# A change to a kernel

A Trainium2 kernel in raw Bass. Each change is traced through the code before it is run; then its result is given, and at the end why.

## The inputs

From the reference program:

~~~python
kernel_name = 'mk_adaln_d1_jaxref_r8_377d10'
_drawn_inputs = setup_inputs
def setup_inputs(seed: int=0):
    np.random.seed(seed)
    _w = jnp.asarray
    def _L0_attn_setup():
        import jax, jax.numpy as jnp
        import numpy as np
        B, T, C = (4, 512, 128)
        key = jax.random.key(seed)
        x = jax.random.normal(key, (B, T, C), dtype=jnp.float32)
        return {'x': x}
    _L0_attn_in = _L0_attn_setup()
    def _L0_ffn_setup():
        import jax, jax.numpy as jnp
        import numpy as np
        B, SEQ, D, E, F = (4, 128, 128, 8, 512)
        CAPACITY = 2
        key = jax.random.key(seed)
        ks = jax.random.split(key, 8)
        x = jax.random.normal(ks[0], (B, SEQ, D), jnp.float32)
        gate_weight = jax.random.normal(ks[1], (E, D), jnp.float32) * 0.006
        W1 = jax.random.normal(ks[2], (E, D, F), jnp.float32) * (1.0 / np.sqrt(D))
        b1 = jnp.zeros((E, F), jnp.float32)
        W2 = jax.random.normal(ks[3], (E, F, D), jnp.float32) * (1.0 / np.sqrt(F))
        b2 = jnp.zeros((E, D), jnp.float32)
        Ws1 = jax.random.normal(ks[4], (D, F), jnp.float32) * (1.0 / np.sqrt(D))
        bs1 = jnp.zeros((F,), jnp.float32)
        Ws2 = jax.random.normal(ks[5], (F, D), jnp.float32) * (1.0 / np.sqrt(F))
        bs2 = jnp.zeros((D,), jnp.float32)
        return {'x': x, 'gate_weight': gate_weight, 'W1': W1, 'b1': b1, 'W2': W2, 'b2': b2, 'Ws1': Ws1, 'bs1': bs1, 'Ws2': Ws2, 'bs2': bs2}
    _L0_ffn_in = _L0_ffn_setup()
    _L0_c = _w((lambda *s: np.random.randn(*s).astype(np.float32) * 0.05)(2, 128))
    _L0_wmod = _w((lambda *s: np.random.randn(*s).astype(np.float32) * 0.05)(128, 6 * 128) * 128 ** (-0.5))
    _d = {'L0_attn_x': _L0_attn_in['x'], 'L0_ffn_gate_weight': _L0_ffn_in['gate_weight'], 'L0_ffn_W1': _L0_ffn_in['W1'], 'L0_ffn_b1': _L0_ffn_in['b1'], 'L0_ffn_W2': _L0_ffn_in['W2'], 'L0_ffn_b2': _L0_ffn_in['b2'], 'L0_ffn_Ws1': _L0_ffn_in['Ws1'], 'L0_ffn_bs1': _L0_ffn_in['bs1'], 'L0_ffn_Ws2': _L0_ffn_in['Ws2'], 'L0_ffn_bs2': _L0_ffn_in['bs2'], 'L0_c': _L0_c, 'L0_wmod': _L0_wmod}
    _x0 = _d['L0_attn_x']
    _d['L0_attn_x'] = jax.random.normal(jax.random.fold_in(jax.random.key(seed), 1), (2, 2048, 128), dtype=_x0.dtype)
    del _x0
    return _d
def setup_inputs(seed=0):
    import zlib
    import numpy as np
    out = dict(_drawn_inputs(seed))
    spreads = {'L0_ffn_b1': (0.0, 2.0),
     'L0_ffn_b2': (0.0, 0.8),
     'L0_ffn_bs1': (0.0, 0.515),
     'L0_ffn_bs2': (0.0, 0.34)}
    factors = {}
    for name, (base, spread) in spreads.items():
        noise = np.random.default_rng([zlib.crc32(name.encode()), seed]).standard_normal(out[name].shape)
        drawn = base * np.exp(spread * noise) if base else spread * noise
        out[name] = jnp.asarray(drawn.astype(out[name].dtype))
    for name, factor in factors.items():
        out[name] = (out[name] * factor).astype(out[name].dtype)
    return out
~~~

## The kernel

This version passes the check below. Parts that the changes do not touch are left out, as marked.

~~~python
from contextlib import ExitStack
import numpy as np
import concourse.bass as bass
from concourse import mybir
ALU = mybir.AluOpType
ACT = mybir.ActivationFunctionType
F32 = mybir.dt.float32
F32R = mybir.dt.float32r
I32 = mybir.dt.int32
U32 = mybir.dt.uint32
F16 = mybir.dt.float16
AX_X = mybir.AxisListType.X
P = 128
D = 128
F = 512
E = 8
NC = F // P
S = 4096
SEQ = 2048
BLK = 512
NB = S // BLK
# ... lines 22 to 38 stand in the diff
XT_STEP = max(UNIT0 + NC * NB - 1 - TIE0, 7)
UNIT1 = TIE0 + XT_STEP + 1
GS0 = NC * NB
# ... lines 42 to 54 stand in the diff
    if UNIT1 <= s < UNIT1 + NC * NU:
# ... lines 56 to 62 stand in the diff
    def give(what, sem, value):
        free.append((uses[what][0], (sem, value)))
    for what, sem, value in (("cols", "v_cols", 1), ("mod", "v_mod", 1), ("gbc", "v_gbc", 1)):
# ... lines 66 to 102 stand in the diff
        elif s == TIE0 + 3:
            take("cum")
            give("cum", "v_dq", 1)
        elif s == TIE0 + 4:
            take("dq")
            give("dq", "a_dq", 1)
            uses["free"] = [mark for k, mark in free if k != 1 and mark]
            free = [f for f in free if f[0] == 1]
    uses["free1"] = [mark for k, mark in free if k == 1 and mark]
    return uses
def adaln_moe(nc, x, gw, w1, b1, w2, b2, ws1, bs1, ws2, bs2, c_in, wmod, consts, ucon, icon, inv, out):
    rows_dram = nc.dram_tensor("rows_scratch", [S + NPAD, ROW], F32, kind="Internal").ap()
    with ExitStack() as ctx:
        def sb(name, shape, dt=F32):
            return ctx.enter_context(nc.sbuf_tensor(name, shape, dt))
        def ps(name):
            return ctx.enter_context(nc.psum_tensor(name, [P, BLK], F32))
        M = {n: ctx.enter_context(nc.semaphore("s_" + n)) for n in SEMS}
# ... lines 121 to 127 stand in the diff
        OUT = sb("OUT", [P, 2, NT, P])
        HT = OUT
        R1 = sb("R1", [P, 8192])
# ... lines 131 to 137 stand in the diff
        ON16 = sb("ON16", [P, P], F16)
        TI = sb("TI", [P, 4], I32)
        IDENT, TRI, ONES = CST[:, 0:P], CST[:, P:2 * P], CST[:, 2 * P:3 * P]
        XG = R1[:, 0:XR * NT * ROW].rearrange("p (k t c) -> p k t c", k=XR, t=NT)
        YE = R1[:, 5280:6304].rearrange("p (k s) -> p k s", k=2)
        YO = R1[:, 6304:7328].rearrange("p (k t c) -> p k t c", k=2, t=NT)
        WS = sb("WS", [P, 2 * F])
        X = R1[:, 0:1536].rearrange("p (k t c) -> p k t c", k=3, t=NT)
        XN = R1[:, 1536:2560].rearrange("p (k t c) -> p k t c", k=2, t=NT)
# ... lines 147 to 153 stand in the diff
        H2F = R1[:, 7680:8192]
        TK = R1[:, 6272:7808].rearrange("p (k s) -> p k s", k=6)
        SC, EX, GT, EQ, CUMX, RK = (TK[:, i, :] for i in range(6))
        SEL = EX
        GBC = sb("GBC", [P, 2, D])
        UC = sb("UC", [P, NU + E + NT * NU + NT])
        IC = sb("IC", [P, BLK + 2], F16)
        UIOTA, E8 = UC[:, 0:NU], UC[:, NU:NU + E]
        SIG = UC[:, NU + E:NU + E + NT * NU]
        PADR = UC[:, NU + E + NT * NU:NU + E + NT * NU + NT]
        IOTA, DT = IC[:, 0:BLK], IC[:, BLK:BLK + 2]
        CMP = R1[:, 7808:7808 + NU * E].rearrange("p (u e) -> p u e", u=NU)
        OH = R1[:, 8000:8000 + NU * E].rearrange("p (u e) -> p u e", u=NU)
        EX8 = sb("EX8", [P, 6, E])
        EIDF = sb("EIDF", [P, NU])
        EIDI = sb("EIDI", [P, NU], I32)
        USED = sb("USED", [P, 1], I32)
        UTI = sb("UTI", [P, 2, E], I32)
        IDXB = sb("IDXB", [P, NU, NT], U32)
        STC = sb("STC", [P, 2])
        DQ = sb("DQ", [P, 2, P], F16)
        HM = INV[:, :, :].rearrange("p k s -> p (k s)").bitcast(F16).rearrange("p (k c s) -> p k c s", k=2, c=2)
        CNB = sb("CNB", [P, 4, NT])
        GJ = sb("GJ", [P, P])
        CB1, CB2 = sb("CB1", [P, 2, NC]), sb("CB2", [P, 3, 1])
        GTM, GT4 = sb("GTM", [P, NT, E]), sb("GT4", [P, 2, NT])
        SCT = R1[:, 5888:6144]
        RED = sb("RED", [P, 3, NB * NT])
        UB = [ps("U0"), ps("U1")]
# ... lines 183 to 189 stand in the diff
        SGN = SM[:, 14:18].rearrange("p (h k) -> p h k", h=2)
        MX = SM[:, 18:22].rearrange("p (h k) -> p h k", h=2)
        GG = SM[:, 22:26].rearrange("p (h k) -> p h k", h=2)
        OP = SM[:, 26:30].rearrange("p (h k) -> p h k", h=2)
# ... lines 194 to 198 left out
        ST = SM[:, 64:112].rearrange("p (k t s) -> p k t s", k=2, t=NT)
        MV = SM[:, 112:128].rearrange("p (k t s) -> p k t s", k=2, t=NT)
# ... lines 201 to 203 left out
        B1, B2, GWC = COL[:, 0:36], COL[:, 36:45], COL[:, 47:55]
        C1, SB2, GBV = OP[:, 1, :], MODv[:, 1, 0:2], GG[:, 1, :]
        LGv = LG[:, 0:256].rearrange("p (t e) -> p t e", e=E)
        EXv = EX.rearrange("p (t e) -> p t e", e=E)
        SCv = SC.rearrange("p (e t) -> p e t", e=E)
        T_I, C_I, M_I = TI[:, 0:1], TI[:, 1:2], TI[:, 2:3]
        NE, UT, UE, OFF = (EX8[:, i, :] for i in range(4))
        OUTF = OUT[:, :, :, :].rearrange("p k t c -> p (k t c)")
        BANK = bank_table()
# ... lines 213 to 219 stand in the diff
            return w[:, F + c * P:F + (c + 1) * P]
        def sync(eng):
            eng.dma_start(CST[:, :], consts).then_inc(M["ld_cst"], 16)
            eng.dma_start(UC[:, :], ucon).then_inc(M["ld_uc"], 16)
            eng.dma_start(IC[:, :], icon).then_inc(M["ld_uc"], 16)
            def load_x(b):
                if b >= 3:
                    eng.wait_ge(M["pe_t2"], b - 2)
                src = x[b * BLK:(b + 1) * BLK, :].rearrange("(t p) c -> p t c", p=P)
                eng.dma_start(X[:, b % 3, :, :], src).then_inc(M[f"ld_x{b % 3}"], 16)
            used = None
            def load_unit(v):
                k = v % WR
                with when(eng, v, used):
                    eng.wait_ge(M["v_eid"], 4)
                    if v >= WR:
                        eng.wait_ge(M["pe_up"], NC * (NB + v - WR) + NC)
                        eng.wait_ge(M["pe_dn"], NC * (NB + v - WR) + NC)
# ... lines 238 to 243 left out
            def load_inv(b):
                if b >= 2:
                    eng.wait_ge(M["v_mt"], b - 1)
# ... lines 247 to 256 left out
            eng.wait_ge(M["v_gbc"], 1)
            for n in range(2):
                eng.dma_start(rows_dram[n * S // 2:(n + 1) * S // 2, D + E:ROW].rearrange("(t p) c -> p t c", p=P),
                              GBC[:, n, :].unsqueeze(1).to_broadcast([P, S // 2 // P, D])).then_inc(M["st_gb"], 16)
            eng.wait_ge(M["v_zero"], 1)
            eng.dma_start(out[S:S + NPAD, :].rearrange("(t p) c -> p t c", p=P), OUT[:, 0, :, :]).then_inc(M["st_z"], 16)
            for t in range(NT):
                eng.dma_start(rows_dram[S + t * P:S + (t + 1) * P, :], OUTF[:, 0:ROW]).then_inc(M["st_z"], 16)
            for s in range(NSTEP):
                for b in range(NB):
                    if s - 4 * b == 3 and b + 3 < NB:
# ... lines 268 to 274 stand in the diff
                if s == TOPK_SLOT + 1:
                    eng.wait_ge(M["g_sct"], 1)
                    eng.dma_start(rows_dram[0:S, D:D + E].rearrange("(t p) e -> p t e", p=P),
                                  SCT.rearrange("p (t e) -> p t e", e=E)).then_inc(M["st_sc"], 16)
# ... lines 279 to 287 stand in the diff
                    eng.wait_ge(M["v_used"], 1)
                    used = eng.value_load(USED[0:1, 0:1], min_val=UMIN, max_val=NU)
                v, c = (s - UNIT1) // NC, (s - UNIT1) % NC
                if v >= 1 and c == 0 and v + WR - 1 < NU:
                    load_unit(v + WR - 1)
        def scalar(eng):
            b1r = b1.rearrange("e (c p) -> (e c) p", p=P)
            for dst, src in ((ROWS[0:32, :], b1r), (ROWS[32:36, :], bs1.rearrange("(c p) -> c p", p=P)),
                             (ROWS[36:44, :], b2), (ROWS[44:45, :], bs2.rearrange("(a p) -> a p", a=1)),
                             (ROWS[45:47, :], c_in), (ROWS[47:55, :], gw)):
                eng.dma_start(dst, src).then_inc(M["ld_rows"], 16)
            eng.dma_start(WMOD, wmod).then_inc(M["ld_wmod"], 16)
            eng.wait_ge(M["v_cols"], 1)
            eng.activation(SIL, COL[:, 45:47], ACT.Silu).then_inc(M["a_sil"], 1)
            used = None
            def gelu(g):
                u, c = g // NC, g % NC
                bias = B1[:, E * NC + c:E * NC + c + 1] if u < NB else CB1[:, (u - NB) % 2, c:c + 1]
                eng.wait_ge(M["pe_up"], g + 1)
                if g >= RING:
                    eng.wait_ge(M["pe_dn"], g - RING + 1)
                if u >= NB:
                    eng.wait_ge(M["v_cb1"], u - NB + 1)
# ... lines 311 to 323 stand in the diff
                    T4 = HB[BANK["t4", b][0]]
                    eng.wait_ge(M["pe_t4"], b + 1)
                    if b:
                        eng.wait_ge(M["v_h2l"], b)
                        eng.wait_ge(M["a_h2"], b)
                        eng.wait_ge(M["pe_t6"], b - 1)
# ... lines 330 to 340 stand in the diff
                        eng.wait_ge(M[f"st_ht{b % 2}"], 16 * (b // 2))
                    else:
# ... lines 343 to 372 stand in the diff
                    eng.wait_ge(M["pe_xt"], v + 1)
                    if v >= 2:
                        eng.wait_ge(M["pe_up"], NC * (NB + v - 2) + NC)
                    eng.activation(XT[:, k, :], RB[0][:, :], ACT.Copy).then_inc(M["a_xh"], 1)
            def ye(v):
                u = NB + v
                with when(eng, v, used):
                    eng.wait_ge(M["pe_dn"], NC * u + NC)
# ... lines 381 to 383 left out
                    eng.activation(YE[:, v % 2, :], YB[u % 2][:, :], ACT.Identity,
                                   bias=CB2[:, v % 3, :]).then_inc(M["a_ye"], 1)
            eng.wait_ge(M["ld_ws"], 32)
            eng.activation(W1h[:, :], WS[:, 0:F], ACT.Copy).then_inc(M["a_w"], 1)
            for s in range(NSTEP):
                g = on_step(s)
                if g is not None:
                    with when(eng, g // NC - NB, used):
                        gelu(g)
                for b in range(NB):
                    if 0 <= s - 4 * b < HEAD_STEPS:
                        head(b, s - 4 * b)
                if s == TOPK_SLOT:
                    eng.wait_ge(M["v_sub"], 1)
                    eng.activation(EX, EX, ACT.Exp).then_inc(M["a_exp"], 1)
# ... lines 399 to 407 stand in the diff
                    eng.activation(DQ[:, :, :].rearrange("p k q -> p (k q)"), bank[:, 0:256],
                                   ACT.Copy).then_inc(M["a_dq"], 1)
                if s == TIE0 + XT_STEP:
                    eng.wait_ge(M["v_used"], 1)
# ... lines 412 to 420 left out
        def vector(eng):
            seq = {"v_tk": 0, "v_st": 0, "v_ds": 0, "v_ix": 0}
            def step(name, ins):
                ins.then_inc(M[name], 1)
                seq[name] += 1
# ... lines 426 to 435 stand in the diff
            eng.tensor_scalar(SGN, MODv[:, :, 4:6], 0.0, 2.0, ALU.is_ge, ALU.mult).then_inc(M["v_mod"], 1)
            eng.wait_ge(M["v_mod"], 2)
            eng.tensor_scalar(SGN, SGN, 1.0, None, ALU.subtract).then_inc(M["v_mod"], 1)
            eng.wait_ge(M["v_mod"], 3)
            eng.tensor_tensor(MX, SGN, MODv[:, :, 4:6], ALU.mult).then_inc(M["v_mod"], 1)
            eng.tensor_scalar(OP, MODv[:, :, 2:4], 1.0, None, ALU.add).then_inc(M["v_mod"], 1)
            eng.wait_ge(M["v_mod"], 5)
            eng.scalar_tensor_tensor(GG, MX, 0.25, SGN, ALU.max, ALU.mult).then_inc(M["v_mod"], 1)
            eng.wait_ge(M["v_mod"], 6)
            eng.tensor_tensor(CA, GG[:, 0, :], OP[:, 0, :], ALU.mult).then_inc(M["v_mod"], 1)
            eng.tensor_tensor(CB, GG[:, 0, :], MODv[:, 0, 0:2], ALU.mult).then_inc(M["v_mod"], 1)
            eng.tensor_scalar(GBS, GG[:, 1, :], B2[:, 8:9], None, ALU.mult).then_inc(M["v_mod"], 1)
            eng.wait_ge(M["ld_cst"], 16)
            for n in range(2):
                eng.tensor_scalar(TMP[:, 0, n * P:(n + 1) * P], IDENT, GG[:, 1, n:n + 1], None,
                                  ALU.mult).then_inc(M["v_gbd"], 1)
            eng.wait_ge(M["pe_gbc"], 1)
            eng.tensor_copy(GBC[:, :, :].rearrange("p n c -> p (n c)"),
                            HB[BANK["gbc"][0]][:, 0:2 * P]).then_inc(M["v_gbc"], 1)
            eng.memset(OUT[:, 0:2, :, :], 0.0).then_inc(M["v_zero"], 1)
            used = None
            eids = {}
            def stats(b, k, src, done):
                if b:
                    eng.wait_ge(M["v_ag2" if k else "v_ag1"], b)
                for t in range(NT):
                    n = step("v_st", eng.bn_stats(ST[:, k, t, :], src[:, t, :]))
                if b:
                    if k == 0:
                        eng.wait_ge(M["v_xn"], b)
                    eng.wait_ge(M["g_rs2" if k else "g_rs1"], b)
                eng.wait_ge(M["v_st"], n)
                for t in range(NT):
                    m = eng.bn_aggr(MV[:, k, t, :], ST[:, k, t, :])
                m.then_inc(M[done], 1)
            def head(b, h):
# ... lines 472 to 476 left out
                elif h == 2:
                    eng.wait_ge(M["g_rs1"], b + 1)
                    eng.wait_ge(M["v_ag1"], b + 1)
                    if b >= 2:
                        eng.wait_ge(M["pe_t1"], b - 1)
                    for t in range(NT):
                        m = eng.tensor_scalar(XN[:, b % 2, t, :], xs[:, t, :], MV[:, 0, t, 0:1], RS[:, 0, 0, t:t + 1],
                                              ALU.subtract, ALU.mult)
                    m.then_inc(M["v_xn"], 1)
                elif h == 4:
                    T1, T2 = HB[BANK["t1", b][0]], HB[BANK["t2", b][0]]
                    init = 0.0 if b % 4 == 0 else CT[:, (b - 1) % 2, BLK - 1:BLK]
                    eng.wait_ge(M["pe_t1"], b + 1)
                    eng.wait_ge(M["ld_cst"], 16)
                    if b:
                        eng.wait_ge(M["v_ct"], b)
                        eng.wait_ge(M["v_mt"], b)
                    eng.tensor_tensor_scan(CT[:, b % 2, :], ONES[:, 0:1].to_broadcast([P, BLK]), T1[:, :], init,
                                           ALU.mult, ALU.add).then_inc(M["v_ct"], 1)
                    eng.wait_ge(M["v_ct"], b + 1)
                    eng.wait_ge(M[f"ld_inv{b % 2}"], 16 * (b // 2 + 1))
# ... lines 498 to 503 stand in the diff
                    eng.wait_ge(M["pe_t2"], b + 1)
# ... lines 505 to 523 stand in the diff
                eng.wait_ge(M["a_exp"], 1)
                n = step("v_tk", eng.tensor_reduce(RED[:, 1, :], EXv, AX_X, ALU.add))
                eng.wait_ge(M["v_tk"], n)
                n = step("v_tk", eng.reciprocal(RED[:, 2, :], RED[:, 1, :]))
                eng.wait_ge(M["v_tk"], n)
                eng.tensor_tensor(SCv.rearrange("p e t -> p t e"), EXv,
                                  RED[:, 2, :].unsqueeze(2).to_broadcast([P, NB * NT, E]),
# ... lines 531 to 535 left out
            def count(i):
                eng.wait_ge(M["v_cand"], i + 1)
                eng.tensor_scalar(GT, SC, C_I.bitcast(F32), None, ALU.is_ge, ALU.add,
                                  accum_out=CNT[:, i % 2:i % 2 + 1]).then_inc(M["v_cnt"], 1)
            def bit(i):
                eng.wait_ge(M["pe_sum"], i + 1)
                eng.wait_ge(M["v_tk"], seq["v_tk"])
                n = step("v_tk", eng.tensor_scalar(M_I, LG[:, 256 + i % 2:257 + i % 2], float(TOPK),
# ... lines 544 to 551 left out
            def ties(s):
                TF = T_I.bitcast(F32)
                ones = ONES[:, 0:1].to_broadcast([P, 256])
                if s == 0:
                    eng.wait_ge(M["v_tk"], seq["v_tk"])
                    eng.wait_ge(M["v_cnt"], len(BITS))
                    eng.tensor_scalar(GT, SC, TF, None, ALU.is_gt, ALU.add,
                                      accum_out=CNT[:, 0:1]).then_inc(M["v_mask"], 1)
# ... lines 560 to 565 stand in the diff
                    eng.wait_ge(M["v_tie"], 1)
                    eng.tensor_tensor(RK, CUMX, bank[:, 256:512], ALU.subtract).then_inc(M["v_tie"], 1)
                    eng.wait_ge(M["v_tie"], 2)
                    eng.tensor_tensor(RK, RK, bank[:, 0:256], ALU.add).then_inc(M["v_tie"], 1)
                elif s == 2:
# ... lines 571 to 574 left out
                    eng.tensor_tensor(TIE[:, :], SEL, GT, ALU.add).then_inc(M["v_sel"], 1)
                elif s == 3:
                    bank = HB[BANK["cum"][0]]
                    TOT, CUM = bank[:, 0:256], bank[:, 256:512]
                    eng.wait_ge(M["pe_cum"], 1)
                    n = step("v_ds", eng.tensor_reduce(NE, TOT.rearrange("p (e t) -> p e t", e=E), AX_X, ALU.add))
                    eng.wait_ge(M["v_ds"], n)
                    c = step("v_ds", eng.tensor_tensor_scan(CUMX, ones, TOT, 0.0, ALU.mult, ALU.add))
                    n = step("v_ds", eng.tensor_scalar(UTI[:, 0, :], NE, 1.0, float(BLK - 1), ALU.mult, ALU.add))
# ... lines 584 to 604 left out
                    eng.tensor_tensor(EQ, GT, CUM, ALU.add).then_inc(M["v_dq"], 1)
                    eng.wait_ge(M["v_dq"], 1)
                    eng.tensor_tensor(CUMX[:, 1:256], EQ[:, 1:256], EQ[:, 0:255], ALU.subtract).then_inc(M["v_dq"], 1)
                    eng.tensor_copy(CUMX[:, 0:1], EQ[:, 0:1]).then_inc(M["v_dq"], 1)
                elif s == 4:
                    bank = HB[BANK["dq"][0]]
                    eng.wait_ge(M["pe_dq"], 1)
# ... lines 612 to 617 left out
                    eng.tensor_reduce(EIDF[:, :], CMP[:, :, :], AX_X, ALU.add).then_inc(M["v_eid"], 1)
# ... lines 619 to 643 left out
            def idx_count(v):
                bank = RB[2]
                c0, c1, c2, c3 = (CNB[:, i, :] for i in range(4))
                ix = 4 * v
                with when(eng, v, used):
# ... lines 649 to 651 left out
                    for s in range(NT):
# ... lines 653 to 655 left out
                        eng.tensor_scalar(GJ[:, :], bank[:, s * P:(s + 1) * P], SIG[:, i:i + 1], None, ALU.is_le,
                                          ALU.add, accum_out=c0[:, s:s + 1]).then_inc(M["v_ix"], 1)
                    eng.wait_ge(M["v_ix"], 6 * v + 4)
                    eng.tensor_tensor(c1, c0, LG[:, 0:NT], ALU.add).then_inc(M["v_gread"], 1)
                    eng.wait_ge(M["v_gread"], v + 1)
                    eng.tensor_tensor(c2, PADR, c1, ALU.subtract).then_inc(M["v_ix"], 1)
# ... lines 662 to 664 left out
                    eng.tensor_tensor(IDXB[:, v, :], c1, c3, ALU.add).then_inc(M["v_idx"], 1)
            def biases(v):
                k = v % 2
                with when(eng, v, used):
                    eng.wait_ge(M["v_eid"], 4)
                    if v >= 2:
                        eng.wait_ge(M["a_gelu"], NC * (NB + v - 2) + NC)
# ... lines 672 to 674 left out
                    if v >= 3:
                        eng.wait_ge(M["a_ye"], v - 2)
                    eng.tensor_copy(CB2[:, v % 3, :], B2[:, bass.ds(r, 1)]).then_inc(M["v_cb2"], 1)
            def yo(v):
                k, r = v % 2, v % XR
                with when(eng, v, used):
# ... lines 681 to 690 left out
                    eng.tensor_reduce(GT4[:, k, :], GTM[:, :, :], AX_X, ALU.add).then_inc(M["v_gt"], 1)
# ... lines 692 to 695 left out
                    for t in range(NT):
                        m = eng.scalar_tensor_tensor(YO[:, k, t, :], RB[1][:, t * P:(t + 1) * P], GT4[:, k, t:t + 1],
                                                     XG[:, r, t, D + E:ROW], ALU.mult, ALU.mult)
                    m.then_inc(M["v_yo"], 1)
            eng.wait_ge(M["a_w"], 1)
            eng.tensor_tensor(W1l[:, :], WS[:, 0:F], W1h[:, :].bitcast(F32), ALU.subtract).then_inc(M["v_wl"], 1)
            for s in range(NSTEP):
                for b in range(NB):
                    if 0 <= s - 4 * b < HEAD_STEPS:
                        head(b, s - 4 * b)
                if s == TOPK_SLOT:
                    softmax(0)
                if s == TOPK_SLOT + 1:
# ... lines 709 to 714 stand in the diff
                    bit(BIT_AT[2 * s + 1])
                if s == TIE0 + XT_STEP:
                    eng.wait_ge(M["v_used"], 1)
# ... lines 718 to 730 left out
        def gpsimd(eng):
            eng.wait_ge(M["ld_cst"], 16)
            eng.tensor_copy(TR16[:, :], TRI).then_inc(M["g_tr"], 1)
            eng.memset(ON16[:, :], 1.0).then_inc(M["g_tr"], 1)
            eng.memset(NHALF, -0.5).then_inc(M["g_half"], 1)
            used = None
            def rstd(b, k):
                eng.wait_ge(M["v_ag2" if k else "v_ag1"], b + 1)
                if k and b:
                    eng.wait_ge(M["a_xn2"], b)
                elif b:
                    eng.wait_ge(M["v_xn"], b)
                if b:
                    eng.wait_ge(M["g_rs2" if k else "g_rs1"], b)
                eng.tensor_scalar(VE[:, k, :], MV[:, k, :, 1], 1.0, EPS, ALU.mult, ALU.add).then_inc(M["g_ve2" if k else "g_ve1"], 1)
                if k:
                    eng.tensor_scalar(NM[:, k, :], MV[:, k, :, 0], -1.0, 0.0, ALU.mult, ALU.add).then_inc(M["g_nm"], 1)
                eng.wait_ge(M["g_ve2" if k else "g_ve1"], b + 1)
                eng.wait_ge(M["g_half"], 1)
                if not k:
                    eng.tensor_tensor(RS[:, k, 0, :], VE[:, k, :], NHALF, ALU.pow).then_inc(M["g_rs1"], 1)
                    return
                eng.tensor_tensor(RS[:, k, 0, :], VE[:, k, :], NHALF, ALU.pow).then_inc(M["g_rs"], 1)
                eng.wait_ge(M["g_rs"], b + 1)
                eng.wait_ge(M["g_nm"], b + 1)
                eng.tensor_tensor(RS[:, k, 1, :], NM[:, k, :], RS[:, k, 0, :], ALU.mult).then_inc(M["g_rs2"], 1)
# ... lines 757 to 772 left out
            def scatter(v):
                with when(eng, v, used):
# ... lines 775 to 780 left out
                    for s in range(NT):
                        eng.indirect_dma_start(
                            out, bass.IndirectOffsetOnAxis(ap=IDXB[:, v, s:s + 1], axis=0), YO[:, v % 2, s, :], None,
                            compute_op=ALU.add, bounds_check=S + NPAD - 1,
                            oob_is_err=True).then_inc(M[f"st_sc{v % 2}"], 16)
            for s in range(NSTEP):
# ... lines 787 to 789 left out
                    elif s - 4 * b == 6:
                        rstd(b, 1)
                if s == TOPK_SLOT + 1:
# ... lines 793 to 804 stand in the diff
                    gather(1)
                elif s == TIE0 + 7:
                    gather(2)
# ... lines 808 to 819 left out
        def tensor(eng):
            used = None
            def bank_free(what):
                k, mark = BANK[what]
                if mark:
                    eng.wait_ge(M[mark[0]], mark[1])
                return HB[k]
            def transposes(bank, src):
                for t in range(NT):
                    m = eng.transpose(bank[:, t * P:(t + 1) * P], src(t), IDENT)
                return m
            eng.wait_ge(M["ld_cst"], 16)
            eng.wait_ge(M["ld_rows"], 96)
            eng.transpose(HB[BANK["cols"][0]][:, 0:55], ROWS[0:55, :], IDENT[0:55, 0:55]).then_inc(M["pe_cols"], 1)
            eng.wait_ge(M["a_sil"], 1)
# ... lines 835 to 838 left out
            m.then_inc(M["pe_mod"], 1)
            eng.wait_ge(M["v_gbd"], 2)
            eng.matmul(HB[BANK["gbc"][0]][:, 0:2 * P], ONES, TMP[:, 0, 0:2 * P], start=True,
                       stop=True).then_inc(M["pe_gbc"], 1)
            def up(g):
                u, c = g // NC, g % NC
                bank = UB[g % 2]
                if g >= 2:
                    eng.wait_ge(M["a_gelu"], g - 1)
                if u < NB:
                    hs, ls = H2h[:, u * BLK:(u + 1) * BLK], H2l[:, u * BLK:(u + 1) * BLK]
                    eng.wait_ge(M["a_h2"], u + 1)
                    eng.wait_ge(M["v_h2l"], u + 1)
                    eng.wait_ge(M["a_w"], 1)
                    eng.wait_ge(M["v_wl"], 1)
                    eng.matmul(bank[:, :], W1h[:, c * P:(c + 1) * P], hs, start=True, stop=False)
                    eng.matmul(bank[:, :], W1h[:, c * P:(c + 1) * P], ls, start=False, stop=False)
                    eng.matmul(bank[:, :], W1l[:, c * P:(c + 1) * P], hs, start=False, stop=True).then_inc(M["pe_up"], 1)
# ... lines 857 to 859 left out
                eng.wait_ge(M["a_xh"], v + 1)
                eng.wait_ge(M[f"ld_wu{k}"], 32 * (v // WR + 1))
                eng.matmul(bank[:, :], WU[:, k, c * P:(c + 1) * P], XT[:, v % 2, :], start=True,
                           stop=True).then_inc(M["pe_up"], 1)
            def down(g):
                u, c = g // NC, g % NC
                bank = YB[u % 2]
                eng.wait_ge(M["a_gelu"], g + 1)
                if u < NB:
                    eng.wait_ge(M["ld_ws"], 32)
# ... lines 870 to 882 stand in the diff
            def head(b, h):
                if h == 3:
                    eng.wait_ge(M["v_xn"], b + 1)
                    T1 = bank_free(("t1", b))
                    transposes(T1, lambda t: XN[:, b % 2, t, :]).then_inc(M["pe_t1"], 1)
                    eng.wait_ge(M[f"ld_x{b % 3}"], 16 * (b // 3 + 1))
                    T2 = bank_free(("t2", b))
                    transposes(T2, lambda t: X[:, b % 3, t, :]).then_inc(M["pe_t2"], 1)
# ... lines 891 to 929 stand in the diff
                    eng.matmul(LG[:, 260:261], ON16[:, :], CNT[:, 0:1], start=True, stop=True)
                    bank = bank_free("tie")
                    eng.matmul(bank[:, 0:256], TR16[:, :], TIE[:, :], start=True, stop=True)
                    eng.matmul(bank[:, 256:512], ON16[:, :], TIE[:, :], start=True, stop=True).then_inc(M["pe_tie"], 1)
                elif s == 3:
                    eng.wait_ge(M["v_sel"], 1)
                    bank = bank_free("cum")
                    eng.matmul(bank[:, 0:256], ON16[:, :], TIE[:, :], start=True, stop=True)
                    eng.matmul(bank[:, 256:512], TR16[:, :], TIE[:, :], start=True, stop=True).then_inc(M["pe_cum"], 1)
                elif s == 4:
                    eng.wait_ge(M["v_dq"], 3)
                    bank = bank_free("dq")
                    for h in range(2):
                        eng.transpose(bank[:, h * P:(h + 1) * P], CUMX[:, h * P:(h + 1) * P], IDENT)
                    for h in range(2):
                        m = eng.transpose(bank[:, (2 + h) * P:(3 + h) * P], GT[:, h * P:(h + 1) * P], IDENT)
                    m.then_inc(M["pe_dq"], 1)
# ... lines 947 to 951 left out
            def idx_mm(v):
                bank = RB[2]
                with when(eng, v, used):
# ... lines 955 to 957 left out
                    else:
                        eng.wait_ge(M["a_dq"], 1)
# ... lines 960 to 969 left out
            def xt(v):
                with when(eng, v, used):
                    eng.wait_ge(M[f"ld_xg{v % XR}"], 64 * (v // XR + 1))
                    if v:
                        eng.wait_ge(M["a_xh"], v)
# ... lines 975 to 977 left out
                    transposes(RB[0], lambda t: XG[:, v % XR, t, 0:D]).then_inc(M["pe_xt"], 1)
            def yt(v):
                with when(eng, v, used):
                    eng.wait_ge(M["a_ye"], v + 1)
# ... lines 982 to 986 left out
                    transposes(RB[1], lambda t: YE[:, v % 2, t * P:(t + 1) * P]).then_inc(M["pe_yt"], 1)
# ... lines 988 to 1066 left out
~~~

## The check

Each version is built for the chip and then run in the instruction-level simulator with its race detector on. The run must end, and the outputs must be finite and agree with the reference within bounds. A version can fail by a data race, a semaphore race, a deadlock, NaN or inf, wrong values, a read of memory that it has not written, or a refusal by the build. The simulator fills memory that was never written with NaN and refuses most reads of bytes that still belong to an earlier tile.

## Change 1, to the kernel above

~~~diff
--- before.py
+++ after.py
@@ -22,17 +22,17 @@
 NT = BLK // P
 TOPK = 2 * S
 EPS = 1e-5
-HEAD_STEPS = 16
-UNIT0 = 44
+HEAD_STEPS = 15
+UNIT0 = 28
 RING = 6
 NU = 2 * NB + E - 1
 ROW = D + E + D
 NPAD = BLK
 XR = 5
 WR = 4
-PACE = 6
+PACE = 4
 UMIN = TOPK // BLK
-TOPK_SLOT = 4 * (NB - 1) + HEAD_STEPS
+TOPK_SLOT = 4 * (NB - 1) + 13
 BITS = list(range(29, -1, -1))
 BIT_AT = {2 * (TOPK_SLOT + 2) + i * PACE // 4: i for i in range(len(BITS))}
 TIE0 = max(BIT_AT) // 2 + 1
@@ -42,13 +42,13 @@
 NSTEP = UNIT1 + NC * (NU + 4)
 SEMS = """ld_cst ld_uc ld_rows ld_x0 ld_x1 ld_x2 ld_wmod ld_ws ld_wu0 ld_wu1 ld_wu2 ld_wu3 ld_inv0 ld_inv1 st_gb st_z st_ht0 st_ht1 st_sc
 st_out0 st_out1 ld_xg0 ld_xg1 ld_xg2 ld_xg3 ld_xg4 st_sc0 st_sc1
-pe_cols pe_mod pe_gbc pe_t1 pe_t2 pe_t3 pe_t4 pe_t6 pe_lr pe_lg pe_up pe_dn pe_out pe_sum pe_tie pe_cum pe_dq
+pe_cols pe_mod pe_gbc pe_t1 pe_t2 pe_t3 pe_t4 pe_t6 pe_lg pe_up pe_dn pe_out pe_sum pe_tie pe_cum pe_dq
 pe_idx pe_xt pe_yt
-a_sil a_w a_xn2 a_h2f a_h2 a_ht a_lr a_gelu a_sh a_out a_exp a_dq a_xh a_ye
-v_cols v_gw v_mod v_gbd v_gbc v_zero v_wl v_st v_ag1 v_ag2 v_xn v_ct v_mt v_x2 v_h2l
+a_sil a_w a_xn2 a_h2f a_h2 a_ht a_gelu a_sh a_x2 a_exp a_dq a_xh a_ye
+v_cols v_mod v_gbd v_gbc v_zero v_wl v_st v_ag1 v_ag2 v_xn v_ct v_mt v_x2 v_h2l v_out
 v_tk v_sub v_sc v_cnt v_cand v_mask v_tie v_sel v_ds v_dq v_stc v_eid v_oh v_used v_hm v_idx v_ix v_gread
 v_cb1 v_cb2 v_gt v_yo
-g_tr g_half g_ve1 g_ve2 g_rs g_nm g_rs1 g_rs2 g_sh g_sct""".split()
+g_tr g_half g_ve1 g_ve2 g_rs g_nm g_rs1 g_rs2 g_sct""".split()
 def on_step(s):
     if UNIT0 <= s < UNIT0 + GS0:
         return s - UNIT0
@@ -56,7 +56,7 @@
         return s - UNIT1 + GS0
     return None
 def bank_table():
-    free = [(k, None) for k in range(5)]
+    free = [(k, None) for k in range(3)]
     uses = {}
     def take(what):
         uses[what] = free.pop(0)
@@ -66,37 +66,32 @@
         take(what)
         give(what, sem, value)
     for s in range(UNIT1 + 8):
-        if s == UNIT0:
-            uses["Y0"], uses["Y1"] = (next(f for f in free if f[0] == k) for k in (3, 4))
-            free = [f for f in free if f[0] < 3]
+        for b in range(NB):
+            h = s - 4 * b
+            if h == 4:
+                give(("t1", b), "v_ct", b + 1)
+                give(("t2", b), "v_x2", b + 1)
+            elif h == 6:
+                give(("t3", b), "a_x2", b + 1)
+            elif h == 10:
+                give(("t4", b), "a_h2f", b + 1)
+            elif h == 14:
+                give(("t6", b), "a_ht", b + 1)
         for b in range(NB):
             h = s - 4 * b
             if h == 3:
                 take(("t1", b))
                 take(("t2", b))
-            elif h == 4:
-                give(("t1", b), "v_ct", b + 1)
-                give(("t2", b), "v_x2", b + 1)
             elif h == 5:
                 take(("t3", b))
-            elif h == 8:
-                give(("t3", b), "a_xn2", b + 1)
             elif h == 9:
                 take(("t4", b))
-            elif h == 10:
-                give(("t4", b), "a_h2f", b + 1)
-            elif h == 12:
+            elif h == 13:
                 take(("t6", b))
-            elif h == 13:
-                give(("t6", b), "a_ht", b + 1)
-            elif h == 14:
-                take(("t5", b))
-            elif h == 15:
-                give(("t5", b), "a_lr", b + 1)
         g = on_step(s - 6)
         if g is not None and g < GS0 and g % NC == NC - 1:
             take(("out", g // NC))
-            give(("out", g // NC), "a_out", g // NC + 1)
+            give(("out", g // NC), "v_out", g // NC + 1)
         if s == TIE0 + 1:
             take("tie")
             give("tie", "v_tie", 3)
@@ -121,7 +116,9 @@
         W1h, W1l = sb("W1h", [P, F], F32R), sb("W1l", [P, F], F32R)
         WU = sb("WU", [P, WR, 2 * F])
         H2h, H2l = sb("H2h", [P, S], F32R), sb("H2l", [P, S], F32R)
-        ACC = sb("ACC", [P, S])
+        ACC = sb("ACC", [P, 2, BLK])
+        X2 = sb("X2", [P, NB, BLK])
+        SHO = sb("SHO", [P, 2, BLK])
         HF = sb("HF", [P, RING, BLK])
         XT = sb("XT", [P, 2, BLK])
         TMP = sb("TMP", [P, 2, BLK])
@@ -131,7 +128,6 @@
         CST = sb("CST", [P, 3 * P])
         COL = sb("COL", [P, 64])
         SM = sb("SM", [P, 192])
-        GWh, GWl = sb("GWh", [P, E], F32R), sb("GWl", [P, E], F32R)
         CNT = sb("CNT", [P, 2], F16)
         TR16 = sb("TR16", [P, P], F16)
         TIE = sb("TIE", [P, 256], F16)
@@ -147,7 +143,6 @@
         XN2 = R1[:, 2560:3072].rearrange("p (t c) -> p t c", t=NT)
         WMOD = R1[:, 5120:5888]
         ROWS = R1[0:64, 5888:6016]
-        LR = R1[0:E, 5120:5632]
         CT = R1[:, 6144:7168].rearrange("p (k s) -> p k s", k=2)
         MT = R1[:, 7168:7680]
         INV = sb("INV", [P, 2, BLK])
@@ -183,7 +178,7 @@
         YB = [ps("Y0"), ps("Y1")]
         RB = [ps("R0"), ps("R1b"), ps("R2")]
         LG = ps("LG")
-        HB = RB + YB
+        HB = RB
         SIL = SM[:, 0:2]
         MOD = SM[:, 2:14]
         MODv = MOD.rearrange("p (h k) -> p h k", h=2)
@@ -213,7 +208,7 @@
         def when(eng, v, used):
             return eng.If(used > v) if v >= UMIN else ExitStack()
         def acc_block(b):
-            return ACC[:, b * BLK:(b + 1) * BLK]
+            return ACC[:, b % 2, :]
         def down_weights(g):
             u, c = g // NC, g % NC
             w = WS if u < NB else WU[:, (u - NB) % WR, :]
@@ -268,7 +263,7 @@
                         load_x(b + 3)
                     elif s - 4 * b == 4 and b + 2 < NB:
                         load_inv(b + 2)
-                    elif s - 4 * b == 13:
+                    elif s - 4 * b == 14:
                         eng.wait_ge(M["a_ht"], b + 1)
                         eng.dma_start(rows_dram[b * BLK:(b + 1) * BLK, 0:D].rearrange("(t p) c -> p t c", p=P),
                                       HT[:, b % 2, :, :]).then_inc(M[f"st_ht{b % 2}"], 16)
@@ -279,9 +274,10 @@
                 g = on_step(s - 6)
                 if g is not None and g < GS0 and g % NC == NC - 1:
                     b = g // NC
-                    eng.wait_ge(M["a_out"], b + 1)
+                    eng.wait_ge(M["v_out"], b + 1)
                     dst = out[b * BLK:(b + 1) * BLK, :].rearrange("(t p) c -> p t c", p=P)
-                    eng.dma_start(dst, OUT[:, b % 2, :, :]).then_inc(M[f"st_out{b % 2}"], 16)
+                    eng.dma_start(dst, SHO[:, b % 2, :].rearrange("p (t c) -> p t c",
+                                                                  t=NT)).then_inc(M[f"st_out{b % 2}"], 16)
                 if s == TIE0 + 5:
                     for i in range(WR):
                         load_unit(i)
@@ -311,13 +307,17 @@
                 eng.activation(HF[:, g % RING, :], UB[g % 2][:, :], ACT.Gelu_apprx_tanh, bias=bias).then_inc(M["a_gelu"], 1)
             def head(b, h):
                 n = b // 4
-                if h == 8:
+                if h == 6:
                     T3 = HB[BANK["t3", b][0]]
+                    eng.wait_ge(M["pe_t3"], b + 1)
+                    eng.activation(X2[:, b, :], T3[:, :], ACT.Copy).then_inc(M["a_x2"], 1)
+                elif h == 8:
+                    eng.wait_ge(M["a_x2"], b + 1)
                     eng.wait_ge(M["g_rs2"], b + 1)
                     if b:
                         eng.wait_ge(M["pe_t4"], b)
                     for t in range(NT):
-                        m = eng.activation(XN2[:, t, :], T3[:, t * P:(t + 1) * P], ACT.Identity,
+                        m = eng.activation(XN2[:, t, :], X2[:, b, t * P:(t + 1) * P], ACT.Identity,
                                            bias=RS[:, 1, 1, t:t + 1], scale=RS[:, 1, 0, t:t + 1])
                     m.then_inc(M["a_xn2"], 1)
                 elif h == 10:
@@ -330,11 +330,12 @@
                     eng.wait_ge(M["v_mod"], 9)
                     if b:
                         eng.wait_ge(M["pe_t6"], b)
+                        eng.wait_ge(M["pe_lg"], b)
                     eng.activation(H2F, T4[:, :], ACT.Identity, bias=SB2[:, n:n + 1],
                                    scale=C1[:, n:n + 1]).then_inc(M["a_h2f"], 1)
                     eng.wait_ge(M["a_h2f"], b + 1)
                     eng.activation(H2h[:, b * BLK:(b + 1) * BLK], H2F, ACT.Copy).then_inc(M["a_h2"], 1)
-                elif h == 13:
+                elif h == 14:
                     T6 = HB[BANK["t6", b][0]]
                     eng.wait_ge(M["pe_t6"], b + 1)
                     if b >= 2:
@@ -343,30 +344,14 @@
                         eng.wait_ge(M["st_z"], 80)
                     eng.activation(HT[:, b % 2, :, :].rearrange("p t c -> p (t c)"), T6[:, :],
                                    ACT.Copy).then_inc(M["a_ht"], 1)
-                elif h == 15:
-                    T5 = HB[BANK["t5", b][0]]
-                    eng.wait_ge(M["pe_lr"], b + 1)
-                    if b:
-                        eng.wait_ge(M["pe_lg"], b)
-                    eng.wait_ge(M["v_mod"], 1)
-                    eng.activation(LR, T5[0:E, :], ACT.Copy).then_inc(M["a_lr"], 1)
             def finish_shared(b):
                 n = b // 4
                 eng.wait_ge(M["pe_dn"], NC * (b + 1))
                 if b >= 2:
-                    eng.wait_ge(M["g_sh"], b - 1)
+                    eng.wait_ge(M["pe_out"], b - 1)
                 eng.wait_ge(M["v_gbc"], 1)
                 eng.activation(TMP[:, b % 2, :], YB[b % 2][:, :], ACT.Identity, bias=GBS[:, n:n + 1],
                                scale=GBV[:, n:n + 1]).then_inc(M["a_sh"], 1)
-            def close(b):
-                bank = HB[BANK["out", b][0]]
-                eng.wait_ge(M["pe_out"], b + 1)
-                if b >= 2:
-                    eng.wait_ge(M[f"st_out{b % 2}"], 16 * (b // 2))
-                else:
-                    eng.wait_ge(M[f"st_ht{b % 2}"], 16 * (NB // 2))
-                eng.activation(OUT[:, b % 2, :, :].rearrange("p t c -> p (t c)"), bank[:, :],
-                               ACT.Copy).then_inc(M["a_out"], 1)
             def copy_x(v):
                 k = v % 2
                 with when(eng, v, used):
@@ -399,9 +384,6 @@
                 g = on_step(s - 4)
                 if g is not None and g < GS0 and g % NC == NC - 1:
                     finish_shared(g // NC)
-                g = on_step(s - 6)
-                if g is not None and g < GS0 and g % NC == NC - 1:
-                    close(g // NC)
                 if s == TIE0 + 4:
                     bank = HB[BANK["dq"][0]]
                     eng.wait_ge(M["v_stc"], 1)
@@ -426,10 +408,6 @@
                 return seq[name]
             eng.wait_ge(M["pe_cols"], 1)
             eng.tensor_copy(COL[:, 0:55], HB[BANK["cols"][0]][:, 0:55]).then_inc(M["v_cols"], 1)
-            eng.wait_ge(M["v_cols"], 1)
-            eng.tensor_copy(GWh[:, :], GWC).then_inc(M["v_gw"], 1)
-            eng.wait_ge(M["v_gw"], 1)
-            eng.tensor_tensor(GWl[:, :], GWC, GWh[:, :].bitcast(F32), ALU.subtract).then_inc(M["v_gw"], 1)
             eng.wait_ge(M["pe_mod"], 1)
             eng.tensor_copy(MOD, HB[BANK["mod"][0]][:, 0:12]).then_inc(M["v_mod"], 1)
             eng.wait_ge(M["v_mod"], 1)
@@ -498,6 +476,8 @@
                     eng.wait_ge(M["v_mod"], 9)
                     if b:
                         eng.wait_ge(M["v_x2"], b)
+                    if b >= 2:
+                        eng.wait_ge(M["pe_t3"], b - 1)
                     eng.scalar_tensor_tensor(MT, CT[:, b % 2, :], CA[:, n:n + 1], INV[:, b % 2, :], ALU.mult,
                                              ALU.mult).then_inc(M["v_mt"], 1)
                     eng.wait_ge(M["v_mt"], b + 1)
@@ -505,19 +485,25 @@
                     eng.scalar_tensor_tensor(acc_block(b), T2[:, :], CB[:, n:n + 1], MT, ALU.add,
                                              ALU.add).then_inc(M["v_x2"], 1)
                 elif h == 6:
-                    eng.wait_ge(M["pe_t3"], b + 1)
-                    stats(b, 1, HB[BANK["t3", b][0]][:, :].rearrange("p (t c) -> p t c", t=NT), "v_ag2")
+                    eng.wait_ge(M["a_x2"], b + 1)
+                    stats(b, 1, X2[:, b, :].rearrange("p (t c) -> p t c", t=NT), "v_ag2")
                 elif h == 11:
                     eng.wait_ge(M["a_h2"], b + 1)
                     eng.tensor_tensor(H2l[:, b * BLK:(b + 1) * BLK], H2F, H2h[:, b * BLK:(b + 1) * BLK].bitcast(F32),
                                       ALU.subtract).then_inc(M["v_h2l"], 1)
+            def close(b):
+                bank = HB[BANK["out", b][0]]
+                eng.wait_ge(M["pe_out"], b + 1)
+                eng.wait_ge(M["a_x2"], b + 1)
+                if b >= 2:
+                    eng.wait_ge(M[f"st_out{b % 2}"], 16 * (b // 2))
+                eng.tensor_tensor(SHO[:, b % 2, :], bank[:, :], X2[:, b, :], ALU.add).then_inc(M["v_out"], 1)
             def softmax(part):
                 if part == 0:
                     eng.wait_ge(M["pe_lg"], NB)
                     n = step("v_tk", eng.tensor_reduce(RED[:, 0, :], LGv, AX_X, ALU.max))
                     eng.wait_ge(M["v_tk"], n)
                     eng.wait_ge(M["pe_t4"], NB)
-                    eng.wait_ge(M["pe_t6"], NB)
                     eng.tensor_tensor(EXv, LGv, RED[:, 0, :].unsqueeze(2).to_broadcast([P, NB * NT, E]),
                                       ALU.subtract).then_inc(M["v_sub"], 1)
                     return
@@ -560,6 +546,7 @@
                     eng.tensor_scalar(TIE[:, :], SC, TF, None, ALU.is_equal).then_inc(M["v_mask"], 1)
                 elif s == 1:
                     bank = HB[BANK["tie"][0]]
+                    eng.wait_ge(M["pe_t6"], NB)
                     eng.wait_ge(M["pe_tie"], 1)
                     n = step("v_tk", eng.tensor_scalar(KR, LG[:, 260:261], -1.0, float(TOPK), ALU.mult, ALU.add))
                     eng.tensor_tensor_scan(CUMX, ones, bank[:, 256:512], 0.0, ALU.mult, ALU.add).then_inc(M["v_tie"], 1)
@@ -709,6 +696,9 @@
                     softmax(1)
                 if 2 * s in BIT_AT:
                     bit(BIT_AT[2 * s])
+                g = on_step(s - 6)
+                if g is not None and g < GS0 and g % NC == NC - 1:
+                    close(g // NC)
                 if 0 <= s - TIE0 <= XT_STEP:
                     ties(s - TIE0)
                 if 2 * s + 1 in BIT_AT:
@@ -793,12 +783,6 @@
                     eng.wait_ge(M["v_sc"], 1)
                     eng.tensor_copy(SCT.rearrange("p (t e) -> p t e", e=E),
                                     SCv.rearrange("p e t -> p t e")).then_inc(M["g_sct"], 1)
-                g = on_step(s - 4)
-                if g is not None and g < GS0 and g % NC == NC - 1:
-                    b = g // NC
-                    eng.wait_ge(M["a_sh"], b + 1)
-                    eng.wait_ge(M["pe_t3"], b + 1)
-                    eng.tensor_tensor(acc_block(b), acc_block(b), TMP[:, b % 2, :], ALU.add).then_inc(M["g_sh"], 1)
                 if s == TIE0 + 4:
                     gather(0)
                 elif s == TIE0 + 6:
@@ -870,13 +854,9 @@
                 else:
                     eng.wait_ge(M[f"ld_wu{(u - NB) % WR}"], 32 * ((u - NB) // WR + 1))
                 if c == 0:
-                    if u < 2:
-                        mark = BANK[f"Y{u}"][1]
-                        if mark:
-                            eng.wait_ge(M[mark[0]], mark[1])
-                    elif u - 2 < NB:
+                    if 0 <= u - 2 < NB:
                         eng.wait_ge(M["a_sh"], u - 1)
-                    else:
+                    elif u - 2 >= NB:
                         eng.wait_ge(M["a_ye"], u - 2 - NB + 1)
                 eng.matmul(bank[:, :], down_weights(g), HF[:, g % RING, :], start=c == 0,
                            stop=c == NC - 1).then_inc(M["pe_dn"], 1)
@@ -891,39 +871,31 @@
                 elif h == 5:
                     eng.wait_ge(M["v_x2"], b + 1)
                     T3 = bank_free(("t3", b))
-                    transposes(T3, lambda t: ACC[:, b * BLK + t * P:b * BLK + (t + 1) * P]).then_inc(M["pe_t3"], 1)
+                    transposes(T3, lambda t: ACC[:, b % 2, t * P:(t + 1) * P]).then_inc(M["pe_t3"], 1)
                 elif h == 9:
                     eng.wait_ge(M["a_xn2"], b + 1)
                     T4 = bank_free(("t4", b))
                     transposes(T4, lambda t: XN2[:, t, :]).then_inc(M["pe_t4"], 1)
                 elif h == 12:
                     eng.wait_ge(M["a_h2f"], b + 1)
+                    eng.wait_ge(M["v_cols"], 1)
+                    for t in range(NT):
+                        j = (b * NT + t) * E
+                        m = eng.matmul(LG[:, j:j + E], H2F[:, t * P:(t + 1) * P], GWC, start=True, stop=True)
+                    m.then_inc(M["pe_lg"], 1)
+                elif h == 13:
+                    eng.wait_ge(M["a_h2f"], b + 1)
                     T6 = bank_free(("t6", b))
                     transposes(T6, lambda t: H2F[:, t * P:(t + 1) * P]).then_inc(M["pe_t6"], 1)
-                elif h == 14:
-                    hs, ls = H2h[:, b * BLK:(b + 1) * BLK], H2l[:, b * BLK:(b + 1) * BLK]
-                    eng.wait_ge(M["a_h2"], b + 1)
-                    eng.wait_ge(M["v_h2l"], b + 1)
-                    eng.wait_ge(M["v_gw"], 2)
-                    T5 = bank_free(("t5", b))
-                    eng.matmul(T5[0:E, :], GWh[:, :], hs, start=True, stop=False)
-                    eng.matmul(T5[0:E, :], GWh[:, :], ls, start=False, stop=False)
-                    eng.matmul(T5[0:E, :], GWl[:, :], hs, start=False, stop=True).then_inc(M["pe_lr"], 1)
-                elif h == 15:
-                    eng.wait_ge(M["a_lr"], b + 1)
-                    for t in range(NT):
-                        j = (b * NT + t) * E
-                        m = eng.transpose(LG[:, j:j + E], LR[:, t * P:(t + 1) * P], IDENT[0:E, 0:E])
-                    m.then_inc(M["pe_lg"], 1)
             def bit(i):
                 eng.wait_ge(M["v_cnt"], i + 1)
                 eng.wait_ge(M["g_tr"], 2)
                 eng.matmul(LG[:, 256 + i % 2:257 + i % 2], ON16[:, :], CNT[:, i % 2:i % 2 + 1], start=True,
                            stop=True).then_inc(M["pe_sum"], 1)
             def close(b):
-                eng.wait_ge(M["g_sh"], b + 1)
+                eng.wait_ge(M["a_sh"], b + 1)
                 bank = bank_free(("out", b))
-                transposes(bank, lambda t: ACC[:, b * BLK + t * P:b * BLK + (t + 1) * P]).then_inc(M["pe_out"], 1)
+                transposes(bank, lambda t: TMP[:, b % 2, t * P:(t + 1) * P]).then_inc(M["pe_out"], 1)
             def ties(s):
                 if s == 1:
                     eng.wait_ge(M["v_mask"], 2)
~~~

### Trace

1. The hunks in order.
 - Constants: `HEAD_STEPS` 15, `UNIT0` 28, `PACE` 4, `TOPK_SLOT` 4*7+13.
 - `SEMS`: drops `pe_lr`, `a_lr`, `a_out`, `v_gw`, `g_sh`; adds `a_x2`, `v_out`.
 - `bank_table`: three banks; head releases precede takes; t5 goes.
 - SBUF: `ACC` becomes two blocks; `X2` and `SHO` are new; `GWh`, `GWl` and `LR` go. `HB = RB`.
 - Sync: HT store at h=14; output store from `SHO`.
 - Scalar: T3 copied to `X2`; XN2 reads `X2`; HT moves to h=14; LR and `close` go; `finish_shared` waits on `pe_out`.
 - Vector: GW split goes; `ACC` write gains `pe_t3`; stats read `X2`; `close` writes `SHO`; the `pe_t6` wait moves to ties(1).
 - Gpsimd: the accumulator add goes.
 - Tensor: YB marks go; fp32 logits at h=12; t6 at h=13; output transposes read `TMP`.

2. Timetable. `TOPK_SLOT` = 41. `BIT_AT` keys are 86+i for i=0..29, all distinct, the last 115. `TIE0` = 57+1 = 58. `XT_STEP` = max(28+32-1-58, 7) = 7, and `UNIT1` = 66. Shared units run at steps 28..59 and `on_step` returns None for 60..65. Output closes fall on 37, 41, ..., 65. Unit u starts at 28+4u, while its `H2h` and `H2l` come at 4u+10 and 4u+11. The counts agree.

3. Can `free.pop(0)` meet an empty list with three banks? Steps 3 mod 4 take t1 and t2, released on the next step. Steps 1 mod 4 take t6, t4 and t3, released on the step after. At s=33 these are t6(5), t4(6), t3(7): exactly three, and `on_step(27)` is None. At s=37 they are t6(6), t4(7) and out(0), since block 8 does not exist: three again. At s=41 they are t6(7) and out(1). Tie, cum and dq come at 59, 61 and 62, when each earlier use has been given back. At 62 the list keeps bank 1, and out(7) at 65 takes it; `free1` then carries `v_out` 8. The table never runs dry.

4. Are the release marks complete? T1 is read by the scan (`v_ct`), T2 by the ACC write (`v_x2`), and T3 now only by `eng.activation(X2[:, b, :], T3[:, :], ACT.Copy)` (`a_x2`). T4 goes by `a_h2f`, T6 by `a_ht`, out by `v_out`. Early trips: t1(0)=0, t2(0)=1, t3(0)=2; at s=13, t6(0)=0, t4(1)=1, t3(2)=2; at s=15, t1(3) takes 0 behind `a_ht` 1, and at 17, t6(1)=2, t4(2)=0, t3(3)=1. `bank_free` waits on each mark, so PE writing and another engine reading one bank, the collision the Trainium skill's PSUM page describes, is kept apart. YB has left `HB`, so u=0 and u=1 need no mark; u=2 waits for `a_sh` 1 and u=8 for `a_sh` 7.

5. Can the overlap of units and heads deadlock? Formerly heads ended at 43 and units began at 44; now steps 28..42 hold both. The PE emission loop is left out. Printed dependencies: PE h=3, 5, 9, 12 and 13 need results issued at earlier steps, and all bank marks come from earlier steps. Scalar `gelu(g)` needs PE `up(g)` of the same step; that needs `a_gelu` g-1 and, for a shared unit, `a_h2`, `v_h2l`, `a_w` and `v_wl`, all issued earlier. `finish_shared(b)` at 35+4b waits `pe_out` b-1, from the close at 29+4b. Scalar h=10 of b at 4b+10 waits `pe_t6` b and `pe_lg` b, issued at 4b+9 and 4b+8. Vector `close` waits for PE `close` of the same step, which needs scalar `a_sh` from an earlier step. Between two bits it does no harm: the earlier bit has already led to its count. No cycle appears.

6. `ACC` with two slots: block 2 overwrites slot 0 after `pe_t3` 1, which means t3(0) has finished; block 7 waits for `pe_t3` 6, t3(5). The only other reader, the gpsimd add, is gone. `X2` has one slot per block and is never rewritten. Stats and XN2 both wait `a_x2` b+1, and vector `close` does too.

7. `H2F` (7680:8192) has readers `a_h2`, `v_h2l`, `pe_lg`, `pe_t6`. The next write waits for all of them, `pe_lg` now included. Does moving the final `pe_t6` wait expose an overlap? TK gives SC 6272, EX 6528, GT 6784, EQ 7040, CUMX 7296 and RK 7552:7808. Only RK touches H2F, by 128 columns. RK is first written in ties(1), after `eng.wait_ge(M["pe_t6"], NB)`. CMP, at 7808, comes in ties(4). EX meets CT, whose reads vector has already waited out through `v_ct` and `v_mt`. EQ meets MT at 7168:7296; the last MT read is covered by `v_x2` through `pe_t3` and `a_x2`.

8. Logits: `H2F[:, t*128...]` [128,128] as lhsT and `GWC` [128,8] give [tokens, E], the layout LR transposes gave. Both are fp32, and `v_cols` covers GWC. Each is a lone start/stop matmul on columns up to 255; the PSUM page says a start clears bits, not data, so neighbouring logits survive. Softmax waits `pe_lg` 8 before reading.

9. Values: the old output was transpose(ACC + TMP); the new one is transpose(TMP) + X2, with X2 the transpose of ACC, both laid out as (t c). The add has one PSUM input and writes SBUF, legal for VectorE. `TMP[:, b % 2]` is rewritten after `pe_out` b-1, that is, block b-2's transposes. The first `TMP` write waits `v_gbc`, behind the gbc matmul that read it.

10. `SHO` slot reuse: b=2 waits `st_out0` 16 and b=7 waits `st_out1` 48, each the full count for its earlier stores. HT at h=14 waits `st_z` 80 for b<2, then `st_ht`; sync stores it after `a_ht`. OUT is no longer overwritten by `close`, so the lost `st_ht` wait guarded nothing that remains.

11. Space: ACC loses 12288 bytes, X2 and SHO add 20480, net about 8 KiB. The printed tensors sum to roughly 141 KiB before, so the limit is far.

12. The gather's and scatter's waits (757-772, 775-780) are left out; neither the store semaphores nor their counts changed. LR's removal takes away a writer from the XG and YE regions. Removed semaphore names have no remaining printed user.

13. Weighing: no fault found. The riskiest new access is RK over H2F, closed by the `pe_t6` wait in ties(1); next is out(0) sharing three banks at step 37, closed by the count in step 3. The unseen emission order leaves some doubt. The forecast is a pass.

Verdict before the run: it passes the check (chance of passing: 79 in 100).

### Result

The version passed the check. It also gave the right result on a Trainium2 chip.

## Why change 1 passed

A near version failed with a data race:

~~~text
PsumBankConflict: PSUM bank conflict (core 0): Activation READ(R2) and the earlier DVE READ(R2) both use PSUM bank 6, partitions 0-31, and nothing orders them: the earlier instruction is DVE instruction #42 and engine Activation is only synchronized with DVE instructions through #30.
Prior Instruction I-1641 : DVE BNStats out=[dt.float32@SM_set+106:[[192, 128], [1, 6]]] in=[dt.float32@R2_set+384:[[512, 128], [1, 128]]]  update:S[s_v_st]++1
Current Instruction I-584 : ACT Activation wait:S[s_pe_t3]>=1 out=[dt.float32@X2_set:[[4096, 128], [1, 512]]] in=[dt.float32@R2_set:[[512, 128], [1, 512]], 0, 1, 0] func=ActivationFunctionType.Copy  update:S[s_a_x2]++1
~~~

From that version to this one:

~~~diff
--- before.py
+++ after.py
@@ -72,6 +72,6 @@
                 give(("t1", b), "v_ct", b + 1)
                 give(("t2", b), "v_x2", b + 1)
-            elif h == 8:
-                give(("t3", b), "a_xn2", b + 1)
+            elif h == 6:
+                give(("t3", b), "a_x2", b + 1)
             elif h == 10:
                 give(("t4", b), "a_h2f", b + 1)
@@ -308,13 +308,15 @@
             def head(b, h):
                 n = b // 4
-                if h == 8:
+                if h == 6:
                     T3 = HB[BANK["t3", b][0]]
                     eng.wait_ge(M["pe_t3"], b + 1)
                     eng.activation(X2[:, b, :], T3[:, :], ACT.Copy).then_inc(M["a_x2"], 1)
+                elif h == 8:
+                    eng.wait_ge(M["a_x2"], b + 1)
                     eng.wait_ge(M["g_rs2"], b + 1)
                     if b:
                         eng.wait_ge(M["pe_t4"], b)
                     for t in range(NT):
-                        m = eng.activation(XN2[:, t, :], T3[:, t * P:(t + 1) * P], ACT.Identity,
+                        m = eng.activation(XN2[:, t, :], X2[:, b, t * P:(t + 1) * P], ACT.Identity,
                                            bias=RS[:, 1, 1, t:t + 1], scale=RS[:, 1, 0, t:t + 1])
                     m.then_inc(M["a_xn2"], 1)
@@ -484,6 +486,6 @@
                                              ALU.add).then_inc(M["v_x2"], 1)
                 elif h == 6:
-                    eng.wait_ge(M["pe_t3"], b + 1)
-                    stats(b, 1, HB[BANK["t3", b][0]][:, :].rearrange("p (t c) -> p t c", t=NT), "v_ag2")
+                    eng.wait_ge(M["a_x2"], b + 1)
+                    stats(b, 1, X2[:, b, :].rearrange("p (t c) -> p t c", t=NT), "v_ag2")
                 elif h == 11:
                     eng.wait_ge(M["a_h2"], b + 1)
~~~

The easiest place to break is the second-norm input in T3. Change 1 adds a ScalarE reader, `eng.activation(X2[:, b, :], T3[:, :], ACT.Copy)`, while VectorE's `stats(b, 1, ...)` used to read the same bank after only `pe_t3`.

This version leaves T3 one reader. The copy waits for `pe_t3`, VectorE waits `eng.wait_ge(M["a_x2"], b + 1)` and reads `X2` in SBUF, and the XN2 activations read `X2` too. The bank is handed on by `give(("t3", b), "a_x2", b + 1)`, which covers that sole reader.

The near version kept `stats` on T3 behind `pe_t3`. Its message names that pair: BNStats reading R2 at offset 384 and the Activation writing `X2`, waiting only for `S[s_pe_t3]>=1`. Both are reads, yet nothing orders them on bank 6, partitions 0-31. The rule comes from the message and agrees with the PSUM page, where a ScalarE read with a VectorE read of one bank and quadrant at once raises `PSUM_COLLISION`.

Before the change T3 also had a VectorE and a ScalarE reader. The ScalarE one waited for `g_rs2`, which follows `v_ag2`, so the statistics had finished.

The trace in hindsight. The forecast was right. Step 4 decided it: T3 is read "now only by" the ScalarE copy, released by `a_x2`. Step 6 completes it, with stats and XN2 both behind `a_x2`. Step 4 spoke only of "PE writing and another engine reading"; the pair that failed nearby is two readers, which the single reader also excludes. Step 13 ranked RK over H2F as riskiest and did not name this pair. One detail is false: step 6 calls the gpsimd add the only other reader of `ACC`, but the old PE `close` also transposed `ACC`; it now reads `TMP`, so the conclusion stands.

The pass settles, for the schedule that was built and the paths that ran with these inputs, the left-out emission order doubted in steps 5 and 13 and the gather and scatter waits left out in step 12. Step 11 summed only the printed tensors; the build accepted the whole allocation.

To carry over. When a change adds a ScalarE read of a PSUM bank that VectorE also reads, check for a wait between the two readers, not only behind the matmul or transpose, and check that the bank's release mark covers the last reader.
